# A change to a kernel

A Trainium2 kernel in raw Bass. Each change is traced through the code before it is run; then its result is given, and at the end why.

## The inputs

From the reference program:

~~~python
kernel_name = 'mk_recurrent_d4_jaxref_r8_5c59cd'
~~~

The reference program's inputs, by name, type and shape:

~~~text
L0_attn_resid_pre: float32 [4, 512, 128]
L0_attn_W_Q: float32 [16, 128, 64]
L0_attn_b_Q: float32 [16, 64]
L0_attn_W_K: float32 [16, 128, 64]
L0_attn_b_K: float32 [16, 64]
L0_attn_W_V: float32 [16, 128, 64]
L0_attn_b_V: float32 [16, 64]
L0_attn_W_O: float32 [16, 64, 128]
L0_attn_b_O: float32 [128]
L0_attn_ln1_w: float32 [128]
L0_attn_ln1_b: float32 [128]
L0_attn_ln2_w: float32 [128]
L0_attn_ln2_b: float32 [128]
L0_ffn_Wr: float32 [128, 16]
L0_ffn_br: float32 [16]
L0_ffn_W1: float32 [16, 128, 128]
L0_ffn_b1: float32 [16, 128]
L0_ffn_g1: float32 [16, 128]
L0_ffn_be1: float32 [16, 128]
L0_ffn_W2: float32 [16, 128, 128]
L0_ffn_b2: float32 [16, 128]
L1_attn_Wq: float32 [128, 32]
L1_attn_Wk: float32 [128, 32]
L1_attn_Wvdown: float32 [128, 32]
L1_attn_Wvup: float32 [32, 128]
L1_ffn_router_w: float32 [128, 8]
L1_ffn_router_b: float32 [8]
L1_ffn_expert_w: float32 [8, 128, 128]
L1_ffn_expert_b: float32 [8, 128]
L2_attn_W_in: float32 [512, 128]
L2_attn_conv_w: float32 [256, 1, 3]
L2_attn_conv_b: float32 [256]
L2_attn_W_x: float32 [96, 256]
L2_attn_W_dt: float32 [256, 64]
L2_attn_b_dt: float32 [256]
L2_attn_A_log: float32 [256, 16]
L2_attn_D_param: float32 [256]
L2_attn_W_out: float32 [128, 256]
L2_attn_gamma: float32 [128]
L2_attn_beta: float32 [128]
L2_ffn_rw1: float32 [128, 128]
L2_ffn_rb1: float32 [128]
L2_ffn_rw2: float32 [128, 8]
L2_ffn_rb2: float32 [8]
L2_ffn_we1: float32 [8, 128, 512]
L2_ffn_be1: float32 [8, 512]
L2_ffn_we2: float32 [8, 512, 128]
L2_ffn_be2: float32 [8, 128]
L3_attn_M_init: float32 [128, 128]
L3_attn_eta_w: float32 [128]
L3_attn_eta_b: float32 [1]
L3_attn_alpha_w: float32 [128]
L3_attn_alpha_b: float32 [1]
L3_attn_gate_w: float32 [128]
L3_attn_gate_b: float32 [1]
L3_attn_vg_w1: float32 [128, 128]
L3_attn_vg_w2: float32 [128, 128]
L3_ffn_router_w: float32 [8, 128]
L3_ffn_w_fc: float32 [8, 512, 128]
L3_ffn_w_proj: float32 [8, 128, 512]
L3_ffn_shared_fc: float32 [512, 128]
L3_ffn_shared_proj: float32 [128, 512]
~~~

## The kernel

This version passes the check below. Parts that the changes do not touch are left out, as marked.

~~~python
from contextlib import ExitStack
import concourse.bass as bass
from concourse import mybir
F32 = mybir.dt.float32
F32R = mybir.dt.float32r
U32 = mybir.dt.uint32
I32 = mybir.dt.int32
ALU = mybir.AluOpType
ACT = mybir.ActivationFunctionType
AX = mybir.AxisListType
P = 128
D = 128
B, S = 4, 512
# ... lines 14 to 17 left out
def build(nc, I, out):
    ctx = ExitStack()
    with ctx:
# ... lines 21 to 24 left out
        def sem(name):
            return ctx.enter_context(nc.semaphore(name))
# ... lines 27 to 37 left out
        zrow = sb("zrow", [P, D])
# ... lines 39 to 55 left out
        WO = sbr("WO", [P, 8, D], c=w0)
# ... lines 57 to 59 left out
        bO = sbr("bO", [P, D], c=w0)
        ln1w = sbr("ln1w", [P, 1], c=w0)
        ln1b = sbr("ln1b", [P, 1], c=w0)
        ln2w = sbr("ln2w", [P, D], c=w0)
        ln2b = sbr("ln2b", [P, D], c=w0)
        Wr0 = sbr("Wr0", [P, 16], c=w0)
        br0 = sbr("br0", [P, 16], c=w0)
        W1 = sbr("W1", [P, 16, P], c=w0)
        g1 = sbr("g1", [16, P], c=w0)
        be1 = sbr("be1", [16, P], c=w0)
        W2 = sbr("W2", [P, 16, D], c=w0)
        b2 = sb("b2", [16, D])
# ... lines 72 to 75 left out
        Wr1 = sb("Wr1", [P, 8])
        br1 = sb("br1", [P, 8])
        EW = sb("EW", [P, 8, D])
        Eb = sb("Eb", [8, D])
        WinT = sb("WinT", [P, 4, P])
        convw = sb("convw", [P, 2, 3])
# ... lines 82 to 85 left out
        Aneg = sb("Aneg", [P, 2, 16])
        Dp = sb("Dp", [P, 2])
        WoutT = sb("WoutT", [P, 2, D])
        gamma = sb("gamma", [P, D])
        beta = sb("beta", [P, D])
        rw1 = sb("rw1", [P, P])
        rb1 = sb("rb1", [P, 1])
        rw2 = sb("rw2", [P, 8])
        rb2 = sb("rb2", [P, 8])
        be1f = sb("be1f", [P, 8, 4])
        be2f = sb("be2f", [8, D])
        M0T = sb("M0T", [P, P])
        eab = sb("eab", [P, 2])
        gw = sb("gw", [P, 1])
        gb = sb("gb", [P, 1])
        vg1T = sb("vg1T", [P, P])
        vg2T = sb("vg2T", [P, P])
        WrT3 = sb("WrT3", [P, 10])
# ... lines 104 to 110 stand in the diff
        s_fc = sem("s_fc_staged")
        s_pj = sem("s_proj_staged")
        s_tr3 = sem("s_proj_transposed")
        s_st3 = sem("s_proj_stored_by_dve")
        s_sa3 = sem("s_proj_stored_by_act")
        s_tr = sem("s_transposed")
        s_cpv = sem("s_stored_by_dve")
        s_cpa = sem("s_stored_by_act")
        s_steps = sem("s_dve_steps")
        s_alog = sem("s_a_log")
        s_x = sem("s_first_input")
        s_zrow = sem("s_rows_zeroed")
        s_w2 = sem("s_layer2_experts")
        s_scat = sem("s_rows_sorted")
        s_back = [sem(f"s_rows_back{b}") for b in range(B)]
        x_out = sem("x_stored")
        def col(ap):
            return ap.rearrange("(p a) -> p a", a=1)
        def bcast(ap, n):
            return ap.rearrange("(a n) -> a n", a=1).to_broadcast([P, n])
        xsort = nc.dram_tensor("xsort", (48 * P, D), F32).ap()
        ysort = nc.dram_tensor("ysort", (48 * P, D), F32).ap()
        X4 = sb("X4", [P, B, T, D])
        XN4 = sb("XN4", [P, B, T, D])
        SA4 = sb("SA4", [P, B, T, D])
        SLU = sb("SLU", [P, 2 * B * T], U32)
        WK0 = sb("WK0", [P, 2, B * T])
        XN = sb("XN", [P, T, D])
        XNT = sb("XNT", [P, S])
        SA = sb("SA", [P, T, D])
        stats = sb("stats", [P, T, 6])
        mv = sb("mv", [P, T, 2])
# ... lines 143 to 148 stand in the diff
            loads = []
            n_st = 0
            def st(src, rows, dst, cols=P):
                nonlocal n_st
                plan.append((n_st, rows, cols, dst))
                loads.append((stage[0:rows, n_st, 0:cols], src))
                n_st += 1
            Win = I["L2_attn_W_in"]
            for m in range(4):
                st(Win[m * P:(m + 1) * P, :], P, WinT[:, m, :])
            for m in range(2):
                st(I["L2_attn_W_x"][:, m * P:(m + 1) * P], 96, WxT[:, m, :])
                st(I["L2_attn_W_dt"][m * P:(m + 1) * P, :], P, WdtT[0:64, m, :], 64)
                st(I["L2_attn_W_out"][:, m * P:(m + 1) * P], P, WoutT[:, m, :])
            st(I["L3_attn_M_init"], P, M0T[:, :])
            st(I["L3_attn_vg_w1"], P, vg1T[:, :])
            st(I["L3_attn_vg_w2"], P, vg2T[:, :])
            wvdT = sbr("wvdT", [32, P], c=c)
            st(I["L1_attn_Wvdown"], P, wvdT[:, :], 32)
            st(I["L3_ffn_router_w"], 8, WrT3[:, 0:8])
            for name, dst in (("L0_attn_b_Q", bQ), ("L0_attn_b_K", bK), ("L0_attn_b_V", bV)):
                st(I[name].rearrange("(j s) k -> j (s k)", s=2), 8, dst[:, :])
            for name, dst in (("L2_attn_conv_b", convb), ("L2_attn_b_dt", bdt), ("L2_attn_D_param", Dp)):
                st(I[name].rearrange("(m p) -> m p", p=P), 2, dst[:, :])
            st(I["L2_ffn_be1"].rearrange("e (c p) -> (e c) p", p=P), 32, be1f[:, :, :].rearrange("p e c -> p (e c)"))
            jobs = []
            for slot, rows, cols, dst in plan:
                jobs.append((stage[0:rows, slot:slot + 1, 0:cols], dst))
            def bank_of(n, src):
                return PS[0:src.shape[2], n % 4, 0:src.shape[0] * src.shape[1]]
            wup = sbr("wup", [32, D], c=c)
            direct = [
# ... lines 181 to 223 stand in the diff
            ]
            block = nc.Block()
            with block:
                @block.sync
                def _(sp):
                    for dst, src in loads:
                        sp.dma_start(dst, src).then_inc(s_small, 16)
# ... lines 231 to 252 stand in the diff
                        act.wait_ge(s_tr, n + 1)
                        nc.scalar.activation(dst, bank_of(n, src), ACT.Copy).then_inc(s_cpa, 1)
                @block.gpsimd
                def _(g):
                    nc.gpsimd.memset(ident[:, :], 0.0).then_inc(s_const, 1)
                    g.wait_ge(s_const, 1)
                    nc.gpsimd.affine_select(out=ident[:, :], in_=ident[:, :], compare_op=ALU.not_equal, fill=1.0,
                                            base=0, pattern=[[-1, P]], channel_multiplier=1).then_inc(s_const, 1)
                    for tile in (WdtT, wqp, wkp):
                        ap = tile[:, :, :] if len(tile.shape) == 3 else tile[:, :]
                        nc.gpsimd.memset(ap, 0.0).then_inc(s_zero, 1)
                    nc.gpsimd.memset(neg_half[:, :], -0.5).then_inc(s_zero, 1)
                    nc.gpsimd.memset(zrow[:, :], 0.0).then_inc(s_zero, 1)
                    nc.gpsimd.memset(half16[:, :], 0.5).then_inc(s_zero, 1)
                    nc.gpsimd.memset(ones[:, :], 1.0).then_inc(s_zero, 1)
                    nc.gpsimd.memset(causal[:, :], 1.0).then_inc(s_const, 1)
                    nc.gpsimd.memset(headsel[:, :, :], 0.0).then_inc(s_const, 1)
# ... lines 270 to 304 left out
                def _(v):
# ... lines 306 to 313 left out
                    for n in range(0, len(jobs), 2):
                        src, dst = jobs[n]
                        v.wait_ge(s_tr, n + 1)
                        nc.vector.tensor_copy(dst, bank_of(n, src)).then_inc(s_cpv, 1)
                    v.wait_ge(s_in, 16 * len(direct))
# ... lines 319 to 321 left out
                def _(pe):
                    pe.wait_ge(s_const, 2)
                    for n, (src, dst) in enumerate(jobs):
# ... lines 325 to 328 left out
                        rows = src.shape[0]
                        for k in range(src.shape[1]):
                            last = nc.tensor.transpose(bank_of(n, src)[:, k * rows:(k + 1) * rows], src[:, k, :],
                                                       ident[0:rows, 0:rows])
                        last.then_inc(s_tr, 1)
                    pe.wait_ge(s_in, 16 * len(direct))
# ... lines 335 to 339 left out
        def norm_stats(link, src):
            for t in range(T):
                last = nc.vector.bn_stats(stats[:, t, :], src[:, t, :])
# ... lines 343 to 346 left out
        def norm_apply(dst, src, done=None):
            for t in range(T):
                last = nc.vector.tensor_scalar(dst[:, t, :], src[:, t, :], mv[:, t, 0:1], rstd[:, t:t + 1],
# ... lines 350 to 353 left out
        def transpose_tiles(pe, bank, src, ready, count=0):
            for t in range(T):
                pe.wait_ge(ready, count + t + 1)
                last = nc.tensor.transpose(PS[:, bank, t * P:(t + 1) * P], src[:, t, :], ident[:, :])
# ... lines 358 to 389 left out
        def rep(ap, n):
            return ap.unsqueeze(2).to_broadcast([P, T, n])
# ... lines 392 to 410 left out
        def shifted_logits(link, rows, bias, E):
# ... lines 412 to 414 left out
            else:
                link(nc.vector.tensor_tensor(lg, rows, bias[:, 0:E].unsqueeze(1).to_broadcast([P, T, E]), ALU.add))
# ... lines 417 to 455 left out
        def chosen_biases(bank):
            for t in range(T):
                last = mm(PS[:, bank, t * P:(t + 1) * P], WGT[0:16, t * P:(t + 1) * P], b2[:, :])
# ... lines 459 to 469 left out
        def layer0():
# ... lines 471 to 539 left out
            with ExitStack() as c:
# ... lines 541 to 599 left out
                GT = PTS[:, 0, :, :].rearrange("p i (e d) -> p i e d", e=4)
                YO = PTS[:, 1, :, :].rearrange("p i (e d) -> p i e d", e=4)
                YG = V[:, 0, 0:2, :, :]
                YC = V[:, 0, 2, :, :]
                def rep3(ap, n):
                    return ap.unsqueeze(2).to_broadcast([P, NT, n])
                def bank_of(key):
                    return first_bank.get(key, 7)
                def ps2(n):
                    b0 = 2 * (n % 2)
                    return PS[:, b0:b0 + 2, :]
                HB = 3
                def hidden_bank(u):
                    return four((2, 3, 6)[u % HB])
                def four(bank):
                    return PS[:, bank, :].rearrange("p (e d) -> p e d", e=4)
                numbers = iota[:, 0, 0:E].unsqueeze(1).to_broadcast([P, NT, E])
# ... lines 617 to 622 stand in the diff
                                if g >= 3:
                                    sp.wait_ge(tp, g - 2)
                                sp.dma_start(XS[:, g % 3, :, :],
                                             xsort[4 * P * g:4 * P * (g + 1), :].rearrange("(i p) d -> p i d", p=P)).then_inc(gx[g % 3], 16)
                            u = g - 6
                            if 0 <= u:
                                sp.wait_ge(oe, u + 1)
                                sp.dma_start(ysort[4 * P * u:4 * P * (u + 1), :].rearrange("(i p) d -> p i d", p=P),
                                             YO[:, u % 2, :, :]).then_inc(yst[u % 2], 16)
                    @block.gpsimd
                    def _(g):
                        plink = linker(g, pl)
                        nc.gpsimd.memset(CC[:, :], 0.0).then_inc(tz, 1)
                        nc.gpsimd.memset(CT[:, :, :], 0.0).then_inc(tz, 1)
                        nc.gpsimd.memset(G[:, :, :], 0.0).then_inc(tz, 1)
                        nc.gpsimd.memset(minus[:, :], -1.0).then_inc(tz, 1)
                        g.wait_ge(tz, 4)
                        nc.gpsimd.memset(CT[64:65, :, :], 1.0).then_inc(tz, 1)
                        g.wait_ge(tz, 5)
                        nc.gpsimd.tensor_copy(G[64:65, :, :], bO[64:65, :].unsqueeze(1).to_broadcast([1, 2, P])).then_inc(tz, 1)
# ... lines 643 to 651 left out
                            plink(norm_pool(plink, rb[:, ts], rb[:, ts]))
                        def again(b):
                            for t in range(T):
                                m = b * T + t
                                g.wait_ge(xn, m + 1)
                                if b:
                                    g.wait_ge(mp, uses["x1t", b - 1] + 1)
                                nc.gpsimd.tensor_scalar(X1[:, t, :], XN4[:, b, t, :], rb[:, m:m + 1], None, ALU.mult).then_inc(x1, 1)
                        def probs(n):
                            q, t = divmod(n, T)
                            g.wait_ge(rc, n + 1)
                            w = (t + 1) * P
                            p = PR0[:, q % 2, :, OFF[t]:OFF[t] + w]
                            nc.gpsimd.tensor_tensor(p, p, R[:, n, :].unsqueeze(2).to_broadcast([P, 2, w]),
                                                    ALU.mult).then_inc(pn, 1)
                        def out_scale(b):
                            g.wait_ge(var2, b + 1)
# ... lines 669 to 674 stand in the diff
                        def scatter(i):
                            if i == 0:
                                g.wait_ge(sl, 1)
                                g.wait_ge(s_zrow, 16)
                            k, m = divmod(i, NT)
                            nc.gpsimd.indirect_dma_start(xsort[:, :], bass.IndirectOffsetOnAxis(SLU[:, i:i + 1], 0),
                                                         XN4[:, m // T, m % T, :], None).then_inc(scat, 16)
                        scales(0)
                        again(0)
                        for n in range(NG):
                            b, i = divmod(n, NP * T)
                            probs(n)
                            if b < B - 1 and i == 3:
                                scales(b + 1)
                            if b < B - 1 and i == 7:
                                again(b + 1)
                            late = 3 * (b == B - 1)
                            if b and i == 11 + late:
                                out_scale(b - 1)
                            if b and i == 17 + late:
# ... lines 695 to 712 left out
                    def _(pe):
# ... lines 714 to 718 left out
                        def spare(key):
# ... lines 720 to 742 left out
                                t, half = divmod(key[2], 2)
                                last = mm(o, X1T[:, b % 2, t * P:(t + 1) * P], WV[:, half * 512:(half + 1) * 512])
                            elif kind == "cc" or kind == "g":
                                if kind == "cc":
                                    pe.wait_ge(cc, NP * (b + 1))
                                    for t in range(3):
                                        last = nc.tensor.transpose(o[0:48, t * P:(t + 1) * P], CC[:, 64 * t:64 * t + 48], ident[:, :])
                                after = b + 1 if kind == "cc" else b
                                if after < B:
                                    pe.wait_ge(vts, after + 1)
                                    for j in range(NP):
                                        last = mm(o[0:48, 3 * P:4 * P], VTS[:, j, :, :].rearrange("p a h -> p (a h)"), WO[:, j, :],
                                                  start=j == 0, stop=j == NP - 1)
                            elif kind == "o":
                                t = key[2]
                                pe.wait_ge(zs, NP * (b + 1))
                                for j in range(NP):
# ... lines 760 to 765 stand in the diff
                                pe.wait_ge(oh, 1)
                                mm(o[:, 0:256], later[:, :], OH[:, :, :].rearrange("p m e -> p (m e)"))
                                last = mm(o[:, 256:512], ones[:, :], OH[:, :, :].rearrange("p m e -> p (m e)"))
                            elif kind == "sel":
                                pe.wait_ge(el, 1)
                                mm(o[:, 0:4 * NF], g1[:, :], OHT[:, :])
                                last = mm(o[:, 64:64 + 4 * NF], be1[:, :], OHT[:, :])
                            last.then_inc(mp, 1)
                        def scores(n):
                            q, t = divmod(n, T)
                            if t == 0:
                                pe.wait_ge(m7, uses["k", q] + 1)
                            if n >= 2:
                                pe.wait_ge(ex, 2 * (n - 1))
                            else:
                                pe.wait_ge(vs, 8)
                            for s in range(2):
                                head = slice(64 * s, 64 * s + 64)
# ... lines 784 to 814 left out
                        def ffn_step(g):
# ... lines 816 to 825 left out
                            if 0 <= u < NF:
# ... lines 827 to 830 left out
                                for i in range(4):
                                    e = (packed >> (4 * i)) & (E - 1)
                                    experts.append(e)
                                    last = mm(hidden_bank(u)[:, i, :], XTL[:, u % 2, i * P:(i + 1) * P],
                                              W1[:, bass.ds(e, 1), :].rearrange("p a h -> p (a h)"))
# ... lines 836 to 845 left out
                            if 0 <= u < NF:
# ... lines 847 to 849 left out
                                for i in range(4):
                                    last = mm(four(7)[:, i, :], GT[:, u % 2, i, :],
                                              W2[:, bass.ds(experts[4 * u + i], 1), :].rearrange("p a h -> p (a h)"))
# ... lines 853 to 893 left out
                    def _(act):
                        def spare(key):
# ... lines 896 to 899 left out
                            src = PS[:, bank_of(key), :]
                            if kind == "q":
                                nc.scalar.activation(QT[:, b % 2, :], src, ACT.Identity, bias=bQs[:, b % NP:b % NP + 1],
                                                     scale=0.125).then_inc(m7, 1)
                            elif kind == "k":
                                nc.scalar.activation(KT[:, b % 2, :], src, ACT.Identity,
                                                     bias=bK[:, b % NP:b % NP + 1]).then_inc(m7, 1)
                            elif kind == "xnt":
                                nc.scalar.activation(XNT[:, :], src, ACT.Copy).then_inc(m7, 1)
                            elif kind == "x1t":
                                nc.scalar.activation(X1T[:, b % 2, :], src, ACT.Identity, bias=ln1b[:, :],
                                                     scale=ln1w[:, :]).then_inc(m7, 1)
                            elif kind == "v":
                                t, half = divmod(key[2], 2)
                                nc.scalar.activation(V[:, b % 2, 4 * half:4 * half + 4, t, :],
                                                     src.rearrange("p (j d) -> p j d", j=4), ACT.Copy).then_inc(m7, 1)
# ... lines 916 to 969 left out
                                exps(n)
                            if LAG - 1 <= n < NG + LAG - 1 and t == 2:
                                store_pt(n + 1 - LAG)
                            if n == (B - 2) * NP * T + 19:
                                act.wait_ge(shifted, 1)
                                nc.scalar.activation(PRR[:, :, :], PRR[:, :, :], ACT.Exp).then_inc(expd, 1)
                        act.wait_ge(trA, NG)
                        act.wait_ge(trB, NG)
                        act.wait_ge(pv, NG)
                        for g in range(NF + 4):
                            ffn_step(g)
                            if g == NF + 1:
                                act.wait_ge(wt, 1)
                                nc.scalar.activation(WGT[0:16, :], PS[0:16, 0, :], ACT.Copy).then_inc(wts, 1)
                        act.wait_ge(ad, 1)
                        nc.scalar.activation(YC, YC, ACT.Silu).then_inc(gt, 1)
                    @block.vector
# ... lines 987 to 992 stand in the diff
                            for t in range(T):
                                last = nc.vector.bn_aggr(mv0[:, b * T + t, :], st0[:, b * T + t, :])
                            last.then_inc(var, 1)
                        def apply(b):
                            v.wait_ge(rs1, b + 1)
                            v.wait_ge(var, b + 1)
                            for t in range(T):
                                m = b * T + t
                                nc.vector.tensor_scalar(XN4[:, b, t, :], X4[:, b, t, :], mv0[:, m, 0:1], ra[:, m:m + 1],
                                                        ALU.subtract, ALU.mult).then_inc(xn, 1)
                        def tail_sums(b):
                            v.wait_ge(m7, uses["x1t", b] + 1)
                            link(nc.vector.reduce_sum(xsum[:, 0:T], X1T[:, b % 2, :].rearrange("p (t q) -> p t q", t=T), AX.X))
                            xt = xtail[:, b % 2, :]
                            link(nc.vector.tensor_copy(xt[:, 2:3], xsum[:, 3:4]))
                            link(nc.vector.tensor_tensor(xt[:, 1:2], xt[:, 2:3], xsum[:, 2:3], ALU.add))
                            nc.vector.tensor_tensor(xt[:, 0:1], xt[:, 1:2], xsum[:, 1:2], ALU.add).then_inc(xtl, 1)
                        def spare(key):
# ... lines 1011 to 1015 left out
                            if kind == "logits":
                                nc.vector.tensor_tensor(LG0[:, b * T:(b + 1) * T, :], o[:, 0:64].rearrange("p (t e) -> p t e", e=E),
                                                        br0[:, :].unsqueeze(1).to_broadcast([P, T, E]), ALU.add)
# ... lines 1019 to 1022 left out
                                nc.vector.tensor_tensor(VTS[:, :, :, :], VT[:, :, :].unsqueeze(3).to_broadcast([P, 8, 3, 16]),
                                                        headsel[:, :, :].unsqueeze(2).to_broadcast([P, 8, 3, 16]),
# ... lines 1025 to 1034 left out
                            elif kind == "o":
                                t = key[2]
                                nc.vector.tensor_tensor(SA4[:, b, t, :], o[:, 0:P], XN4[:, b, t, :], ALU.add).then_inc(m7, 1)
                            elif kind == "w1":
                                w = W1[:, 4 * b:4 * b + 4, :].rearrange("p e h -> p (e h)")
# ... lines 1040 to 1046 left out
                        def out_stats(b):
                            v.wait_ge(m7, uses["o", b, T - 1] + 1)
                            for t in range(T):
                                last = nc.vector.bn_stats(st2[:, t, :], SA4[:, b, t, :])
# ... lines 1051 to 1054 left out
                        def out_apply(b):
# ... lines 1056 to 1059 left out
                            for t in range(T):
                                last = nc.vector.tensor_scalar(MT[:, t, :], SA4[:, b, t, :], mv2[:, t, 0:1], rc2[:, t:t + 1],
                                                               ALU.subtract, ALU.mult)
                            last.then_inc(sn, 1)
                        def row_max(n):
# ... lines 1065 to 1068 left out
                            link(nc.vector.tensor_tensor(d, d, causal[:, 3 * P:4 * P + more].unsqueeze(1).to_broadcast([P, 2, P + more]), ALU.mult))
# ... lines 1070 to 1098 left out
                        def route(part):
# ... lines 1100 to 1120 left out
                            elif part == 6:
# ... lines 1122 to 1124 left out
                                link(nc.vector.tensor_tensor(WK0[:, :, :], MX0[:, :, :], rt0[:, :, 2].unsqueeze(1).to_broadcast([P, 2, NT]), ALU.mult))
# ... lines 1126 to 1138 left out
                            elif part == 8:
# ... lines 1140 to 1144 left out
                                link(nc.vector.tensor_tensor(INC[:, :, :], INC[:, :, :], CNT[:, :].unsqueeze(2).to_broadcast([P, E, NT]), ALU.add))
# ... lines 1146 to 1153 left out
                            elif part == 11:
# ... lines 1155 to 1158 left out
                                link(nc.vector.tensor_tensor(TE[:, :, :], places[0:1, 0:4 * NF].unsqueeze(2).to_broadcast([1, 4 * NF, E]),
                                                             CUM[0:1, :].unsqueeze(1).to_broadcast([1, 4 * NF, E]), ALU.is_ge))
                            elif part == 12:
                                link(nc.vector.reduce_sum(TEF[:, :], TE[:, :, :], AX.X))
                                link(nc.vector.tensor_scalar(TEF[:, :], TEF[:, :], float(E - 1), None, ALU.min))
                                link(nc.vector.tensor_tensor(TEP[:, :].rearrange("o (g i) -> o g i", i=4),
                                                             TEF[:, :].rearrange("o (g i) -> o g i", i=4),
                                                             radix[:, :].unsqueeze(1).to_broadcast([1, NF, 4]), ALU.mult))
# ... lines 1167 to 1200 left out
                        for n in range(NG + LAG):
# ... lines 1202 to 1223 left out
                            if 1 <= b < B:
                                late = 3 * (b == B - 1)
                                if i == 10 + late:
                                    out_stats(b - 1)
                                if i == 16 + late:
# ... lines 1229 to 1250 left out
                        gate_and_add(link, YC, SA4[:, 0, :, :], X4[:, 0, :, :], X4[:, 0, :, :])
        def layer1():
# ... lines 1253 to 1263 left out
            with ExitStack() as c:
# ... lines 1265 to 1279 left out
                with nc.Block() as block:
                    @block.sync
                    def _(sp):
                        load_layer3(sp, *weights3)
                        load_layer2(sp)
# ... lines 1285 to 1298 left out
                    def _(pe):
# ... lines 1300 to 1302 left out
                        def queries_keys(j):
                            pe.wait_ge(xts, j + 1)
                            pe.wait_ge(sm, T * j)
                            for i, w in enumerate((wqp, wkp)):
                                mm(PS[:, 6 + i, :], w[:, :], XT[:, j % 2, :]).then_inc(qk, 1)
                        def logits(j):
                            gate_logits(XT[:, j % 2, :], Wr1, NE, 0).then_inc(lg, 1)
                        def scores(j, t):
                            if t < 2:
                                pe.wait_ge(qks, 2 * j + 2)
                            else:
                                pe.wait_ge(sm, T * j + t - 1)
                            mm(PS[:, 6 + t % 2, :], QK[:, 0, t * P:(t + 1) * P], QK[:, 1, :]).then_inc(sc, 1)
                        def v_rows(j):
                            pe.wait_ge(shifted, j + 1)
                            for t in range(T):
                                last = mm(PS[:, 0, t * P:(t + 1) * P], XT[:, j % 2, t * P:(t + 1) * P], wv1[:, :])
                            last.then_inc(vp, 1)
# ... lines 1321 to 1327 stand in the diff
                                last = mm(PS[:, 1 + n % 3, t * P:(t + 1) * P], XT[:, b % 2, t * P:(t + 1) * P], EW[:, e, :])
                            last.then_inc(yp, 1)
                        def weights(b):
                            pe.wait_ge(wgs, b + 1)
                            if b + 1 < B:
                                pe.wait_ge(ya, b + 1)
                            else:
                                pe.wait_ge(vs, B)
                            for t in range(T):
                                last = nc.tensor.transpose(PS[0:NE, 0, t * P:(t + 1) * P], WG2[:, b % 2, t, :], ident[:, :])
                            last.then_inc(wT, 1)
                        def biases(b):
                            pe.wait_ge(wTs, b + 1)
                            weighted_biases(0, NE, Eb).then_inc(bi, 1)
                        def transposes(b, t):
                            n = T * b + t
                            pe.wait_ge(ex, n + 1)
                            if n >= 2:
# ... lines 1346 to 1504 left out
                    def _(v):
                        link = linker(v, dv)
                        def stats_in(j):
                            if j:
                                v.wait_ge(rs, j)
                            norm_stats(link, X4[:, j, :, :]).then_inc(var, 1)
                        def apply_in(j):
# ... lines 1512 to 1514 left out
                            norm_apply(XN, X4[:, j, :, :], xn)
                        def router(j):
                            v.wait_ge(lg, j + 1)
                            shifted_logits(link, logit_rows(0, NE), br1, NE).then_inc(shifted, 1)
# ... lines 1519 to 1563 left out
                        def finish(b):
                            v.wait_ge(gt, b + 1)
                            v.wait_ge(so, T * (b + 1))
                            gate_and_add(link, GS[:, :, :], SA[:, :, :], X4[:, b, :, :], X4[:, b, :, :]).then_inc(xo, 1)
                        def finish_next(b):
                            v.wait_ge(gn, b)
                            link(gate_and_add(link, YC[:, :, :], SA4[:, b, :, :], X4[:, b, :, :], X4[:, b, :, :]))
# ... lines 1571 to 1614 left out
        def layer2():
# ... lines 1616 to 1655 left out
            with ExitStack() as c:
# ... lines 1657 to 1674 left out
                E = EW[:, :, :].rearrange("p (m a) d -> p m (a d)", m=2)
                ZS = SA4[:, 0:2, :, :].rearrange("p m t d -> p m (t d)")
                GS = SA4[:, 2, :, :]
                XD = [SA4[:, 3, :, :].rearrange(flat), SA[:, :, :].rearrange(flat)]
# ... lines 1679 to 1681 left out
                with nc.Block() as block:
                    @block.sync
                    def _(sp):
                        sp.dma_start(wrow, bcast(I["L2_attn_conv_w"].rearrange("e a k -> (e a k)"), 768)).then_inc(wr, 16)
# ... lines 1686 to 1730 left out
                    def _(pe):
                        def spare(key):
# ... lines 1733 to 1742 left out
                            elif kind == "r1":
                                last = mm(o, rw1[:, :], xt)
                            elif kind == "logits":
                                pe.wait_ge(m0, read("r1", b))
                                for t in range(T):
                                    last = mm(o[:, t * NE:(t + 1) * NE], H1[:, t * P:(t + 1) * P], rw2[:, 0:NE])
# ... lines 1749 to 1764 left out
                            elif kind == "bias":
                                for t in range(T):
                                    last = mm(o[:, t * P:(t + 1) * P], WGT[0:NE, t * P:(t + 1) * P], be2f[0:NE, :])
# ... lines 1768 to 1843 left out
                    def _(act):
                        o = PS[:, 0, :]
                        def apply_in(b):
                            act.wait_ge(rs, b + 1)
                            for t in range(T):
                                nc.scalar.activation(XN4[:, b, t, :], X4[:, b, t, :], ACT.Identity, bias=shift[:, t:t + 1],
# ... lines 1850 to 1858 left out
                        def router(b):
# ... lines 1860 to 1862 left out
                            nc.scalar.activation(H1, o, ACT.Silu, bias=rb1[:, :]).then_inc(m0, 1)
# ... lines 1864 to 1982 left out
                    def _(v):
                        link = linker(v, dv)
                        o = PS[:, 0, :]
                        def stats_in(b):
                            if b:
                                v.wait_ge(rs, b)
                            norm_stats(link, X4[:, b, :, :]).then_inc(var, 1)
                        def take_logits(b):
                            v.wait_ge(mp, read("logits", b))
                            lg = LG[:, :, 0:NE]
                            nc.vector.tensor_tensor(lg, o[:, 0:T * NE].rearrange("p (t e) -> p t e", e=NE),
                                                    rb2[:, :].unsqueeze(1).to_broadcast([P, T, NE]), ALU.add).then_inc(m0, 1)
# ... lines 1995 to 2028 left out
                        def inputs(k):
# ... lines 2030 to 2034 left out
                            nc.vector.tensor_tensor(H[:, k % 4, :, :], DTX[:, b % 2, :, :],
                                                    PS[:, 1, :].unsqueeze(1).to_broadcast([P, 2, S]), ALU.mult).then_inc(bm, 1)
# ... lines 2037 to 2083 left out
                        def finish(b):
                            x = XN4[:, b, :, :]
                            v.wait_ge(xo2, T * (b + 1))
                            link(nc.vector.tensor_tensor(x, x, gamma[:, :].unsqueeze(1).to_broadcast([P, T, D]), ALU.mult))
                            link(nc.vector.tensor_tensor(x, x, beta[:, :].unsqueeze(1).to_broadcast([P, T, D]), ALU.add))
                            v.wait_ge(gs, b + 1)
                            link(nc.vector.tensor_tensor(x, x, GS, ALU.mult))
                            nc.vector.tensor_tensor(X4[:, b, :, :], X4[:, b, :, :], x, ALU.add).then_inc(xo, 1)
# ... lines 2092 to 2094 left out
                        for m in range(2):
                            row = wrow[:, 384 * m:384 * (m + 1)].rearrange("p (e k) -> p k e", k=3)
                            nc.vector.tensor_tensor(WJ[:, m, :, :], WinT[:, m, :].unsqueeze(1).to_broadcast([P, 3, P]), row,
# ... lines 2098 to 2155 left out
        def load_layer2(sp):
            sp.dma_start(we1[:, :, :], I["L2_ffn_we1"].rearrange("e d h -> d e h")).then_inc(s_w2, 16)
            sp.dma_start(we2[:, :, :, :].rearrange("p e c d -> p (e c) d"),
                         I["L2_ffn_we2"].rearrange("e (c p) d -> p (e c) d", p=P)).then_inc(s_w2, 16)
        def load_layer3(sp, fcT, pjT, fc_stage, pj_stage):
            sp.dma_start(fc_stage[:, 0:32, :],
                         I["L3_ffn_w_fc"].rearrange("e (c p) d -> p (e c) d", p=P)).then_inc(s_fc, 16)
            sp.dma_start(fc_stage[:, 32:36, :],
                         I["L3_ffn_shared_fc"].rearrange("(c p) d -> p c d", p=P)).then_inc(s_fc, 16)
            sp.dma_start(pj_stage[:, 0:32, :].rearrange("p (e c) f -> p e (c f)", c=4),
                         I["L3_ffn_w_proj"].rearrange("e o f -> o e f")).then_inc(s_pj, 16)
            sp.dma_start(pj_stage[:, 32:36, :].rearrange("p (e c) f -> p e (c f)", c=4),
# ... lines 2168 to 2198 left out
        def layer3(fcT, pjT):
# ... lines 2200 to 2225 left out
            with ExitStack() as c:
# ... lines 2227 to 2279 left out
                ACC = SA4
# ... lines 2281 to 2293 left out
                def rep3(ap, n):
                    return ap.unsqueeze(2).to_broadcast([P, NT, n])
                def four(bank):
                    return PS[:, bank, 0:B * CH].rearrange("p (b c) -> p b c", b=B)
                half2 = halfsel[:, :].unsqueeze(1).to_broadcast([P, NT, 2])
                diag = slice(0, NM * NM, NM + 1)
                numbers = iota[:, 0, 0:E].unsqueeze(1).to_broadcast([P, NT, E])
# ... lines 2301 to 2308 left out
                with nc.Block() as block:
                    @block.sync
                    def _(sp):
                        for b in range(B):
                            sp.wait_ge(xn, T * (b + 1))
                            sp.dma_start(xrows[b * S:(b + 1) * S, :].rearrange("(t p) d -> p t d", p=P),
                                         XN4[:, b, :, :]).then_inc(xst, 16)
                        for i in range(NS - 4, NS):
                            sp.wait_ge(sy[i % 4], 16 * (i // 4 + 1))
                        for b in range(B):
                            for k in range(2):
                                a = k * B * S + b * S
                                sp.dma_start(YB[:, b, k, :, :],
                                             yrows[a:a + S, :].rearrange("(t p) d -> p t d", p=P)).then_inc(yl[b], 16)
                        for b in range(B):
                            sp.wait_ge(done, b + 1)
                            sp.dma_start(out_t[b], XN4[:, b, :, :]).then_inc(x_out, 16)
                    @block.gpsimd
                    def _(g):
# ... lines 2328 to 2335 left out
                        nc.gpsimd.tensor_copy(N[:, :, :], M0T[:, :].unsqueeze(1).to_broadcast([P, B, P])).then_inc(zeroed, 1)
# ... lines 2337 to 2364 left out
                    def _(pe):
# ... lines 2366 to 2372 left out
                        def logits(b):
                            pe.wait_ge(xts, b + 1)
                            for t in range(T):
                                a = 10 * (T * b + t)
                                last = mm(PS[:, 7, a:a + 10], XNT4[:, b, t * P:(t + 1) * P], WrT3[:, :])
# ... lines 2378 to 2600 left out
                    def _(v):
                        link = linker(v, dv)
                        def stats3(b):
                            for t in range(T):
                                last = nc.vector.bn_stats(st3[:, b * T + t, :], X4[:, b, t, :])
# ... lines 2606 to 2609 left out
                        def apply3(b):
                            v.wait_ge(rs, b + 1)
                            v.wait_ge(var, b + 1)
                            for t in range(T):
                                m = b * T + t
                                nc.vector.tensor_scalar(XN4[:, b, t, :], X4[:, b, t, :], mv3[:, m, 0:1], rstd3[:, m:m + 1],
                                                        ALU.subtract, ALU.mult).then_inc(xn, 1)
                        def place_masks(part):
                            if part >= 2:
                                v.wait_ge(rm, part - 1)
                            nc.vector.tensor_tensor(PM[:, part % 2, :, :], places[:, :].unsqueeze(1).to_broadcast([P, 8, P]),
                                                    PLF[:, 1, 8 * part:8 * part + 8].unsqueeze(2).to_broadcast([P, 8, P]),
# ... lines 2622 to 2654 left out
                        nc.vector.tensor_tensor(SG[:, :, :], rows[:, :, 8:10],
                                                eab[:, :].unsqueeze(1).to_broadcast([P, NT, 2]), ALU.add).then_inc(eas, 1)
# ... lines 2657 to 2679 left out
                        nc.vector.tensor_tensor(WK3[:, :, :], MX3[:, :, :], rt3[:, :, 2].unsqueeze(1).to_broadcast([P, 2, NT]), ALU.mult)
# ... lines 2681 to 2694 left out
                        nc.vector.tensor_tensor(TE[:, :, :], places[0:1, 0:NS].unsqueeze(2).to_broadcast([1, NS, E]),
                                                CUM[0:1, :].unsqueeze(1).to_broadcast([1, NS, E]), ALU.is_ge)
# ... lines 2697 to 2699 left out
                        link(nc.vector.tensor_tensor(INC[:, :, :], INC[:, :, :], CNT[:, :].unsqueeze(2).to_broadcast([P, E, NT]), ALU.add))
# ... lines 2701 to 2710 left out
                        link(nc.vector.tensor_tensor(SLM, places[:, 0:NS].unsqueeze(1).to_broadcast([P, 2 * NT, NS]),
                                                     PLF[:, 0, :].unsqueeze(2).to_broadcast([P, 2 * NT, NS]), ALU.is_equal))
                        nc.vector.tensor_tensor(SLM, SLM, rownum[:, :].unsqueeze(2).to_broadcast([P, 2 * NT, NS]),
# ... lines 2714 to 2720 left out
                        nc.vector.tensor_scalar(GK[:, :], KM[:, :], gw[:, :], None, ALU.mult).then_inc(gp, 1)
# ... lines 2722 to 2726 left out
                        link(nc.vector.tensor_tensor(digits, digits, radix[:, :].unsqueeze(1).to_broadcast([1, NG, 8]), ALU.mult))
# ... lines 2728 to 2733 left out
                        nc.vector.tensor_scalar(GK[:, :], PS[:, 6, 0:NM], gb[:, :], None, ALU.add).then_inc(gs_, 1)
# ... lines 2735 to 2753 left out
                        for k in range(NC):
# ... lines 2755 to 2781 left out
                            if not last_chunk:
# ... lines 2783 to 2786 left out
                                nc.vector.scalar_tensor_tensor(N[:, :, :], N2[:, :, :], 30.0,
                                                               nr.unsqueeze(2).to_broadcast([P, B, P]), ALU.mult,
# ... lines 2789 to 2803 left out
                        def gate_out(b):
                            v.wait_ge(gt, b + 1)
                            v.wait_ge(fos, b + 1)
                            gate_and_add(link, GS[:, b % 2, :, :], SA3[:, b % 2, :, :], X4[:, b, :, :],
# ... lines 2808 to 2825 left out
        with nc.Block() as block:
            @block.sync
            def _(sp):
                sp.wait_ge(x_out, 16 * B)
# ... lines 2830 to 2846 left out
~~~

## The check

Each version is built for the chip and then run in the instruction-level simulator with its race detector on. The run must end, and the outputs must be finite and agree with the reference within bounds. A version can fail by a data race, a semaphore race, a deadlock, NaN or inf, wrong values, a read of memory that it has not written, or a refusal by the build. The simulator fills memory that was never written with NaN and refuses most reads of bytes that still belong to an earlier tile.

## Change 1, to the kernel above

~~~diff
--- before.py
+++ after.py
@@ -104,7 +104,8 @@
         s_zero = sem("s_zeroed")
         s_const = sem("s_constants")
         s_sort = sem("s_sort_constants")
-        s_in = sem("s_layer0_loads")
+        s_in = sem("s_first_weights")
+        s_rest = sem("s_weights_behind")
         s_pad = sem("s_padded_loads")
         s_late = sem("s_late_loads")
         s_small = sem("s_small_staged")
@@ -143,6 +144,34 @@
         rstd = sb("rstd", [P, T])
         x_t = I["L0_attn_resid_pre"].rearrange("b (t p) d -> b p t d", p=P)
         out_t = out.rearrange("b (t p) d -> b p t d", p=P)
+        rest = [
+            (W1[:, :, :], I["L0_ffn_W1"].rearrange("e c h -> c e h")),
+            (SA4[0:1, :, :, :].rearrange("p b t d -> p (b t d)"), I["L0_ffn_b1"].rearrange("(a e) h -> a (e h)", a=1)),
+            (ln2w[:, :], bcast(I["L0_attn_ln2_w"], D)),
+            (ln2b[:, :], bcast(I["L0_attn_ln2_b"], D)),
+            (g1[:, :], I["L0_ffn_g1"]),
+            (be1[:, :], I["L0_ffn_be1"]),
+            (W2[:, :, :], I["L0_ffn_W2"].rearrange("e h o -> h e o")),
+            (b2[:, :], I["L0_ffn_b2"]),
+            (Eb[:, :], I["L1_ffn_expert_b"]),
+            (be2f[:, :], I["L2_ffn_be2"]),
+            (Wr1[:, :], I["L1_ffn_router_w"]),
+            (br1[:, :], bcast(I["L1_ffn_router_b"], 8)),
+            (convw[:, :, :], I["L2_attn_conv_w"].rearrange("(m p) a k -> p m (a k)", p=P)),
+            (gamma[:, :], bcast(I["L2_attn_gamma"], D)),
+            (beta[:, :], bcast(I["L2_attn_beta"], D)),
+            (rw1[:, :], I["L2_ffn_rw1"]),
+            (rb1[:, :], col(I["L2_ffn_rb1"])),
+            (rw2[:, :], I["L2_ffn_rw2"]),
+            (rb2[:, :], bcast(I["L2_ffn_rb2"], 8)),
+            (WrT3[:, 8:9], col(I["L3_attn_eta_w"])),
+            (WrT3[:, 9:10], col(I["L3_attn_alpha_w"])),
+            (eab[:, 0:1], bcast(I["L3_attn_eta_b"], 1)),
+            (eab[:, 1:2], bcast(I["L3_attn_alpha_b"], 1)),
+            (gw[:, :], col(I["L3_attn_gate_w"])),
+            (gb[:, :], bcast(I["L3_attn_gate_b"], 1)),
+        ]
+        late = (EW[:, :, :], I["L1_ffn_expert_w"].rearrange("e h d -> h e d"))
         with ExitStack() as c:
             stage = sbr("stage", [P, 40, P], c=c)
             plan = []
@@ -181,43 +210,14 @@
                 (WQ[:, :, :].rearrange("p j (s k) -> p (j s) k", s=2), I["L0_attn_W_Q"].rearrange("h d k -> d h k")),
                 (WK[:, :, :].rearrange("p j (s k) -> p (j s) k", s=2), I["L0_attn_W_K"].rearrange("h d k -> d h k")),
                 (WV[:, :].rearrange("p (h k) -> p h k", k=64), I["L0_attn_W_V"].rearrange("h d k -> d h k")),
-                (WO[:, :, :], I["L0_attn_W_O"].rearrange("(j s) k d -> (s k) j d", s=2)),
-                (bO[:, :], bcast(I["L0_attn_b_O"], D)),
                 (ln1w[:, :], col(I["L0_attn_ln1_w"])),
                 (ln1b[:, :], col(I["L0_attn_ln1_b"])),
-                (ln2w[:, :], bcast(I["L0_attn_ln2_w"], D)),
-                (ln2b[:, :], bcast(I["L0_attn_ln2_b"], D)),
                 (Wr0[:, :], I["L0_ffn_Wr"]),
                 (br0[:, :], bcast(I["L0_ffn_br"], 16)),
-                (W1[:, :, :], I["L0_ffn_W1"].rearrange("e c h -> c e h")),
-                (SA4[0:1, :, :, :].rearrange("p b t d -> p (b t d)"), I["L0_ffn_b1"].rearrange("(a e) h -> a (e h)", a=1)),
-                (g1[:, :], I["L0_ffn_g1"]),
-                (be1[:, :], I["L0_ffn_be1"]),
-                (W2[:, :, :], I["L0_ffn_W2"].rearrange("e h o -> h e o")),
-                (b2[:, :], I["L0_ffn_b2"]),
-                (Eb[:, :], I["L1_ffn_expert_b"]),
-                (be2f[:, :], I["L2_ffn_be2"]),
+                (bO[:, :], bcast(I["L0_attn_b_O"], D)),
                 (wup[:, :], I["L1_attn_Wvup"]),
-                (Wr1[:, :], I["L1_ffn_router_w"]),
-                (br1[:, :], bcast(I["L1_ffn_router_b"], 8)),
-                (convw[:, :, :], I["L2_attn_conv_w"].rearrange("(m p) a k -> p m (a k)", p=P)),
-                (gamma[:, :], bcast(I["L2_attn_gamma"], D)),
-                (beta[:, :], bcast(I["L2_attn_beta"], D)),
-                (rw1[:, :], I["L2_ffn_rw1"]),
-                (rb1[:, :], col(I["L2_ffn_rb1"])),
-                (rw2[:, :], I["L2_ffn_rw2"]),
-                (rb2[:, :], bcast(I["L2_ffn_rb2"], 8)),
-                (WrT3[:, 8:9], col(I["L3_attn_eta_w"])),
-                (WrT3[:, 9:10], col(I["L3_attn_alpha_w"])),
-                (eab[:, 0:1], bcast(I["L3_attn_eta_b"], 1)),
-                (eab[:, 1:2], bcast(I["L3_attn_alpha_b"], 1)),
-                (gw[:, :], col(I["L3_attn_gate_w"])),
-                (gb[:, :], bcast(I["L3_attn_gate_b"], 1)),
+                (WO[:, :, :], I["L0_attn_W_O"].rearrange("(j s) k d -> (s k) j d", s=2)),
             ]
-            late = [
-                (EW[:, :, :], I["L1_ffn_expert_w"].rearrange("e h d -> h e d")),
-            ]
-            n_late = len(late)
             padded = [
                 (wqp[:, 0:32], I["L1_attn_Wq"]),
                 (wkp[:, 0:32], I["L1_attn_Wk"]),
@@ -231,22 +231,16 @@
                     sp.wait_ge(s_zero, 7)
                     for dst, src in padded:
                         sp.dma_start(dst, src).then_inc(s_pad, 16)
-                    sp.wait_ge(s_in, 16 * len(direct))
-                    for dst, src in late:
-                        sp.dma_start(dst, src).then_inc(s_late, 16)
-                    sp.dma_start(xsort.rearrange("(i p) d -> p i d", p=P),
-                                 zrow[:, :].unsqueeze(1).to_broadcast([P, 48, D])).then_inc(s_zrow, 16)
                     sp.wait_ge(s_pad, 16 * len(padded))
                 @block.scalar
                 def _(act):
-                    for b in range(B):
-                        act.dma_start(X4[:, b, :, :], x_t[b]).then_inc(s_x, 16)
+                    act.dma_start(X4[:, 0, :, :], x_t[0]).then_inc(s_x, 16)
                     act.dma_start(Aneg[:, :, :], I["L2_attn_A_log"].rearrange("(m p) n -> p m n", p=P)).then_inc(s_alog, 16)
                     for dst, src in direct:
                         act.dma_start(dst, src).then_inc(s_in, 16)
                     act.wait_ge(s_alog, 17)
                     nc.scalar.activation(Aneg[:, :, :], Aneg[:, :, :], ACT.Exp).then_inc(s_alog, 1)
-                    act.wait_ge(s_x, 16 * B)
+                    act.wait_ge(s_x, 16)
                     act.wait_ge(s_zero, 1)
                     for n in range(1, len(jobs), 2):
                         src, dst = jobs[n]
@@ -617,6 +611,14 @@
                 with nc.Block() as block:
                     @block.sync
                     def _(sp):
+                        for b in range(1, B):
+                            sp.dma_start(X4[:, b, :, :], x_t[b]).then_inc(s_x, 16)
+                        for dst, src in rest:
+                            sp.dma_start(dst, src).then_inc(s_rest, 16)
+                        sp.dma_start(*late).then_inc(s_late, 16)
+                        sp.dma_start(xsort.rearrange("(i p) d -> p i d", p=P),
+                                     zrow[:, :].unsqueeze(1).to_broadcast([P, 48, D])).then_inc(s_zrow, 16)
+                        sp.wait_ge(s_rest, 16 * len(rest))
                         sp.wait_ge(scat, 16 * 2 * NT)
                         for g in range(NF + 6):
                             if g < NF:
@@ -669,6 +671,7 @@
                             norm_pool(plink, mv2[:, :, 1], rc2[:, :]).then_inc(rs3, 1)
                         def out_norm(b):
                             g.wait_ge(sn, b + 1)
+                            g.wait_ge(s_rest, 16 * len(rest))
                             plink(nc.gpsimd.tensor_tensor(MT[:, :, :], MT[:, :, :], ln2w[:, :].unsqueeze(1).to_broadcast([P, T, D]), ALU.mult))
                             plink(nc.gpsimd.tensor_tensor(MT[:, :, :], MT[:, :, :], ln2b[:, :].unsqueeze(1).to_broadcast([P, T, D]), ALU.add))
                             nc.gpsimd.tensor_tensor(SA4[:, b, :, :], SA4[:, b, :, :], MT[:, :, :], ALU.add).then_inc(s_done, 1)
@@ -760,6 +763,7 @@
                                     mm(o[:, 0:P], V[:, b % 2, j, t, :], WO[:, j, :], start=j == 0, stop=False)
                                 last = mm(o[:, 0:P], CT[:, t, :], G[:, b % 2, :], start=False, stop=True)
                             elif kind == "w1":
+                                pe.wait_ge(s_rest, 16 * len(rest))
                                 mm(o, ones[:, :], W1[:, 4 * b:4 * b + 4, :].rearrange("p e h -> p (e h)"), start=True, stop=False)
                                 last = mm(o, minus[0:1, :], SA4[0:1, b, :, :].rearrange("p t d -> p (t d)"), start=False, stop=True)
                             elif kind == "rank":
@@ -987,6 +991,7 @@
                     def _(v):
                         link = linker(v, dv)
                         def stats(b):
+                            v.wait_ge(s_x, 16 * B if b else 16)
                             for t in range(T):
                                 last = nc.vector.bn_stats(st0[:, b * T + t, :], X4[:, b, t, :])
                             link(last)
@@ -1321,7 +1326,7 @@
                         def expert(b, e):
                             n = NE * b + e
                             if n == 0:
-                                pe.wait_ge(s_late, 16 * n_late)
+                                pe.wait_ge(s_late, 16)
                             if n >= 3:
                                 pe.wait_ge(ad, n - 2)
                             for t in range(T):
~~~

### Trace

1. The hunks, in order.
 - Semaphores: `s_in` gets a new string, and `s_rest` is a new semaphore.
 - A new list `rest` of 25 loads, and `late` becomes one (dst, src) tuple. Destinations are W1, row 0 of SA4, ln2w, ln2b, g1, be1, W2, b2, Eb, be2f, Wr1, br1, convw, gamma, beta, rw1, rb1, rw2, rb2, two columns of WrT3, two of eab, gw, gb.
 - `direct` loses those entries; bO and WO move towards its end.
 - First block, SP: the `s_in` wait, the EW load and the xsort zeroing go.
 - First block, ACT: only X4[:,0] is loaded, and the `s_x` wait falls from 64 to 16.
 - Layer 0, SP: loads X4 for b=1..3, then rest, EW, the xsort zeroing, then waits for `s_rest` at 400.
 - Pool `out_norm`, PE "w1" and DVE `stats` gain waits.
 - Layer 1 `expert`: the literal 16 replaces `16 * n_late`.

2. X4 and `s_x`. The first block issues one DMA, so `s_x` reaches 16, and ACT waits for that with `act.wait_ge(s_x, 16)` before its block ends. Layer 0 adds three DMAs of 16, giving 64. For b=0 the line is `v.wait_ge(s_x, 16 * B if b else 16)`, so the wait is for 16. Could increments of the new DMAs meet it in place of batch 0's? The value is already 16 from batch 0 alone before the layer 0 block starts, so its data has landed whatever follows. For b=1, 2 and 3 the wait is for 64, the sum of all four. The Trainium skill's DMA page warns that two DMAs in flight on one semaphore make intermediate counts meaningless; no intermediate count is waited on here, only the full total.

3. Other readers of X4[:, b≥1]. `apply(b)` runs on DVE and waits for `var` at b+1, which is raised only after `stats(b)`. Pool's `again` reads XN4, gated by `xn`. `gate_and_add` comes at the end of the same DVE stream. All printed readers sit behind the 64.

4. Row 0 of SA4. The writer is a DMA on `s_rest`. The reader is PE kind "w1": `mm(o, minus[0:1, :], SA4[0:1, b, ...])`, right after `pe.wait_ge(s_rest, 16 * len(rest))`. 25 entries times 16 is 400, and SP issues exactly 25 increments of 16, so the wait is for the full sum. DVE writes the same bytes in kind "o": `nc.vector.tensor_tensor(SA4[:, b, t, :], ...)`. Can that write meet the DMA in flight? "o" of b destroys the b1 rows that "w1" of b reads, so w1(b) has to precede o(b) for the existing arithmetic. For b=0, w1(0) then precedes o(0) on PE, and the DVE add consumes o(0)'s PSUM result. The DMA covers all four batches in one transfer, so it is over for o(1) to o(3) as well. The spare schedule that sets this order is left out; it is unchanged.

5. W1. PE reads `W1[:, 4*b:4*b+4, :]` after the wait. DVE's "w1" arm takes the PSUM result of that matmul and writes W1, so it stands behind PE. `ffn_step` reads W1 and W2 on PE and needs the corrected W1, so PE has passed the w1 wait earlier in its own stream. The same holds for b2 in `chosen_biases`. Kind "sel" reads g1 and be1 after `el`, a result of routing; its position against w1 is in left-out lines, though routing needs logits of every batch.

6. ln2w and ln2b. The only printed reader is `out_norm` on Pool, with `g.wait_ge(s_rest, 400)` in front of both the multiply and the add. DVE and PE both wait for `s_in` at 16·len(direct) in the first block, and the list length shrinks with the list. WO, Wr0, br0, ln1w, ln1b and wup also stay there, so kinds "g", "logits" and "x1t" have their data.

7. First-block readers of moved tiles. After `v.wait_ge(s_in, ...)` three lines are left out, and after PE's five; part of Pool's body is left out too. The printed work is transposes of `stage` and the weights3/wv1 preparation. WrT3[:,0:8] is written there by a transpose copy, while the DMAs write columns 8 and 9, which are disjoint. No printed line reads a moved tile there.

8. Later layers. Eb, be2f, Wr1, br1, gamma, beta, rw1 to rb2, eab, gw and gb are read in layers 1 to 3. SP waits for `s_rest` inside the layer 0 block, so the block cannot end with one in flight. This also keeps the w0 tiles (W1, W2, g1, be1, ln2w, ln2b) from being written after release. SP passes that wait before its `scat` wait.

9. zrow and xsort. SP used to wait for `s_zero` at 7 before reading zrow. The count is WdtT, wqp, wkp =3, neg_half 4, zrow 5, half16 6, ones 7. The wait is still in the first block before `padded`, so SP itself has passed it. The scatter has `g.wait_ge(s_zrow, 16)` at i=0, met by one DMA. SP issues it before waiting for `scat`, so there is no cycle between SP and Pool.

10. EW. The load is one DMA, raising `s_late` to 16; `expert` waits for 16 at n=0, and later experts follow on PE. `n_late` was 1, so the value agrees. Layer 2 reuses EW as E after layer 1 has read it.

11. Names. `sp.dma_start(*late)` reads `late` from `build`. The assignments `late = 3 * (b == B - 1)` lie inside the Pool and DVE functions and are local to them. Do those functions also use the tuple? The printed lines do not. `rest` is used in Pool and PE closures and is not rebound in print. W1 and the rest exist before the list is built; `wup`, allocated later inside `c`, stays in `direct`.

12. Liveness and legality. None of the new layer 0 DMAs waits on compute, so the new waits in PE, Pool and DVE always complete. Moving plain copies from ACT to SP keeps them on a hardware descriptor queue with the same access patterns. No SBUF is added, only one semaphore; the total is not printed.

13. Weighing. No printed access is uncovered. The riskiest is the b1 row loaded into SA4, which DVE overwrites in layer 0; `pe.wait_ge(s_rest, 16 * len(rest))` in "w1" closes it. What stays open is a reader of a moved tile in an omitted line, such as g1 or be1 outside PE. The forecast is a pass.

Verdict before the run: it passes the check (chance of passing: 82 in 100).

### Result

The version passed the check. It also gave the right result on a Trainium2 chip.

## Why change 1 passed

A near version failed with a semaphore race:

~~~text
SemaphoreRace: DVE (I-6153) waits for semaphore $118 s_first_input >= 32, which can be met by SP (I-411) (incremented it to 32) and also by SP (I-413) (incremented it to 64): on hardware the wait may pass after either.
~~~

From that version to this one:

~~~diff
--- before.py
+++ after.py
@@ -672,4 +672,5 @@
                         def out_norm(b):
                             g.wait_ge(sn, b + 1)
+                            g.wait_ge(s_rest, 16 * len(rest))
                             plink(nc.gpsimd.tensor_tensor(MT[:, :, :], MT[:, :, :], ln2w[:, :].unsqueeze(1).to_broadcast([P, T, D]), ALU.mult))
                             plink(nc.gpsimd.tensor_tensor(MT[:, :, :], MT[:, :, :], ln2b[:, :].unsqueeze(1).to_broadcast([P, T, D]), ALU.add))
@@ -991,5 +992,5 @@
                         link = linker(v, dv)
                         def stats(b):
-                            v.wait_ge(s_x, 16 * (b + 1))
+                            v.wait_ge(s_x, 16 * B if b else 16)
                             for t in range(T):
                                 last = nc.vector.bn_stats(st0[:, b * T + t, :], X4[:, b, t, :])
~~~

The easiest break is in batches 1 to 3 of `X4`. Layer 0's SP now issues three DMAs, each raising `s_x` by 16 with no wait between them, after batch 0's 16 was already waited for. The near version waited for `16 * (b + 1)`, so `stats(1)` needed 32. The message says that SP I-411 or I-413 can meet that 32. The DMA page gives the reason: the engines of a DMA finish independently, so increments of two transfers in flight can fill one count before either has landed whole. `stats(1)` could then read batch 1 too early.

`v.wait_ge(s_x, 16 * B if b else 16)` leaves two waits. 16 is reached by batch 0's load alone, and ACT's `act.wait_ge(s_x, 16)` in the first block already required it. 64 is the sum of all four loads, so no subset meets it. `s_rest` follows the same rule: 25 loads, and the printed waits are for the full 400.

The rule that decides the case comes from the message, and the DMA page supports it.

The trace in hindsight. The forecast was right. Step 2 decided it: 16 is complete before the later loads start, and 64 is their full sum. One detail is false: step 7 says the printed first-block work includes "the weights3/wv1 preparation", but the printed lines there show transposes, copies, constants and an Exp, with no such preparation. The recount holds: 25 entries give 400, `s_zero` reaches 7, and `s_x` reaches 64. Step 4's order of "w1" before "o" rests on the left-out schedule, and steps 6 and 7 could not exclude hidden early readers of moved tiles. The pass settles these doubts for the simulator; the chip run adds a right result but no proof of every order.

To carry over. When loads are moved so that several DMAs are in flight on one semaphore, check that each wait is either met before the next DMA is issued or asks for the sum of all of them; a running count per transfer is unsafe when nothing orders a later transfer's increments after the wait or after the increments it counts.
